# A change to a kernel

A Trainium2 kernel in raw Bass. Each change is traced through the code before it is run; then its result is given, and at the end why.

## The inputs

From the reference program:

~~~python
kernel_name = 'mk_hybrid_d1_jaxref_r8_02cb15'
~~~

The reference program's inputs, by name, type and shape:

~~~text
L0_attn_a_x: float32 [2, 1024, 256]
L0_attn_a_w_qkv: float32 [256, 288]
L0_attn_a_b_qkv: float32 [288]
L0_attn_a_w_fc: float32 [256, 256]
L0_attn_a_b_fc: float32 [256]
L0_attn_b_Wq: float32 [256, 256]
L0_attn_b_Wk: float32 [256, 256]
L0_attn_b_Wv: float32 [256, 256]
L0_attn_b_Wo: float32 [256, 256]
L0_ffn_w12: float32 [8, 256, 256]
L0_ffn_w3: float32 [8, 256, 128]
L0_ffn_router_w: float32 [8, 256]
L0_ffn_expert_bias: float32 [8]
L0_ffn_sw1: float32 [1024, 256]
L0_ffn_sw2: float32 [1024, 256]
L0_ffn_sw3: float32 [256, 1024]
~~~

## The kernel

This version passes the check below. Parts that the changes do not touch are left out, as marked.

~~~python
from contextlib import ExitStack
import numpy as np
import concourse.bass as bass
from concourse import mybir
F32 = mybir.dt.float32
F32R = mybir.dt.float32r
BF16 = mybir.dt.bfloat16
U16 = mybir.dt.uint16
U32 = mybir.dt.uint32
ACT = mybir.ActivationFunctionType
ALU = mybir.AluOpType
AX = mybir.AxisListType
NB, N, E = 2, 1024, 256
H, D = 16, 16
P = 128
T = NB * N
TT = T // P
CH = 512
NCH = T // CH
TC = CH // P
KE = E // P
G = H // 4
STEPS = NB * G
QT = N // P
HALF = QT // 2
NEXP = 8
UNITS = 16
FS = UNITS * NCH
EPS = 1e-5
NEG = -1e30
ROWS = 96
ALIBI = 6
PRODUCTS = [(0, 0), (1, 0), (2, 0), (0, 1), (1, 1), (0, 2)]
RUNS = [(0, 3), (3, 5), (5, 6)]
SBANKS = 3
KM_BANKS = (0, 1, 2)
SU_BANKS = (3, 6, 7)
def score_units():
    units = []
    for qt in range(QT):
        if qt >= HALF:
            units += [(qt, 0, j, 1, CH, False) for j in range(4)]
        width = P * (qt % HALF + 1)
        share = min(4, CH // width)
        units += [(qt, qt // HALF, j, share, width, True) for j in range(0, 4, share)]
    return units
SU = score_units()
NSU = len(SU) + 1
QUADS = [(kt, part) for kt in range(QT) for part in range(kt // HALF, 2)]
PIECES = 4 * len(QUADS)
LAST_QUAD = (QUADS.index((HALF - 1, 0)), QUADS.index((QT - 1, 1)))
def queries(q):
    kt, part = QUADS[q]
    return max(CH * part, P * kt), CH * (part + 1)
def last_quad(S, q):
    kt, part = QUADS[q]
    same = [n for n, (k, a) in enumerate(QUADS) if a == part and k % 2 == kt % 2]
    at = same.index(q)
    n = len(QUADS) * S + same[at - 1] - (len(QUADS) if at == 0 else 0)
    return n if n >= 0 else None
# ... lines 61 to 74 left out
FC_BEHIND = {10 + 3 * t: t for t in range(QT)}
PV_LAG = 2
PV_BEHIND = 1
INVERT_AT, DIVIDE_AT = (3, 21), (14, 34)
QKV = [[("kv", 0), ("q", 0), ("q", 1)],
       [("q", 0), ("q", 1), ("k", 0), ("k", 1), ("v", 0), ("v", 1)]]
SPLIT = [3, 4]
STATS_AT = (5, 7)
PBUFS = 6
def qkv_index(l, c, m):
    return (l and NCH * len(QKV[0])) + len(QKV[l]) * c + m
def split_index(l, c, m):
    return (l and NCH * SPLIT[0]) + SPLIT[l] * c + m
def turns(l, s):
    return (l and len(range(s % SBANKS, STEPS, SBANKS))), s // SBANKS + 1
def wait(eng, sem, count):
    if not isinstance(count, int) or count > 0:
        eng.wait_ge(sem, count)
def split_product(pe, out, terms):
    for n, (lh, ll, rh, rl) in enumerate(terms):
        pe.matmul(out, lh, rh, start=n == 0, stop=False)
        pe.matmul(out, ll, rh, start=False, stop=False)
        last = pe.matmul(out, lh, rl, start=False, stop=n == len(terms) - 1)
    return last
def program(nc, x, w_a, b_a, fc_a, b_fc, w_b, fc_b, w_units, router, ebias, iota, consts, slopes, krows, out):
    x_v = x.rearrange("b (t p) e -> p (b t) e", p=P)
    out_v = out.rearrange("b (t p) e -> p (b t) e", p=P)
    w_a_v = w_a.rearrange("(k p) m -> p k m", p=P)
    w_b_v = w_b.rearrange("(k p) m -> p k m", p=P)
    router_v = router.rearrange("(k p) m -> p k m", p=P)
    q_parts = [nc.dram_tensor(f"q_parts{l}", (NB, 3, D, H, N), BF16).ap() for l in range(2)]
    inverses = nc.dram_tensor("inverses", (2 * STEPS, 2, 4, CH), F32).ap()
    k_parts = [nc.dram_tensor(f"k_parts{l}", (NB, 3, D, (1, H)[l], N), BF16).ap() for l in range(2)]
    with ExitStack() as ctx:
        def sb(name, shape, dt):
            return ctx.enter_context(nc.sbuf_tensor(name, shape, dt))
        def sem(name):
            return ctx.enter_context(nc.semaphore(name))
        xs = sb("xs", [P, TT, E], F32)
        st = sb("st", [P, TT, 6], F32)
        mv = sb("mv", [P, TT, 2], F32)
        ve = sb("ve", [P, TT], F32)
        rstd = sb("rstd", [P, TT], F32)
        zero = sb("zero", [P, 1], F32)
        mhalf = sb("mhalf", [P, TC], F32)
        cst = sb("cst", [P, 3, P], F32)
        ident = cst[:, 0, :]
        cstb = sb("cstb", [P, 3, P], BF16)
        identb, mask_q, mask_k = cstb[:, 0, :], cstb[:, 1, :], cstb[:, 2, :]
        bias_a = sb("bias_a", [P, 3], F32)
        wraw = sb("wraw", [P, KE, 768], F32)
        wp_h, wp_l = (sb(f"wp_{n}", [P, KE, 768], F32R) for n in "hl")
        wfc = sb("wfc", [P, G // 2, E], F32)
        bias_fc = sb("bias_fc", [P, E], F32)
        rt_h, rt_l = (sb(f"rt_{n}", [P, KE, P], F32R) for n in "hl")
        vp = sb("vp", [P, TT, H, 32], F32)
        ebb = sb("ebb", [P, NEXP], F32)
        iota8 = sb("iota8", [P, NEXP], F32)
        comb = sb("comb", [P, TT, UNITS], F32)
        mc = sb("mc", [P, 2, 4, QT], F32)
        mab = sb("mab", [P, 2, 2, 4, HALF], F32)
        nmx = sb("nmx", [32, 2, 3, P], BF16)
        nmr = sb("nmr", [32, P], F32)
        xn = sb("xn", [P, 2, TC, E], F32)
        ou = sb("ou", [P, N], F32)
        sums = sb("sums", [32, 2, 2, CH // 8], F32)
        kb = 1024
        size = [32 * kb, 32 * kb, 48 * kb]
        base = [((nc.sbuf_base + 63) // 64) * 64]
        for n in size:
            base.append(base[-1] + n)
        ctx.enter_context(nc.sbuf_tensor("arena", [P, base[-1] - nc.sbuf_base], mybir.dt.uint8))
        def region(r, plan):
            at, found = base[r], []
            for name, shape, dt in plan:
                found.append(nc.alloc_sbuf_tensor_at(name, shape, dt, offset=at))
                at += int(np.prod(shape[1:])) * (2 if dt == BF16 else 4)
            assert at <= base[r] + size[r], (name, at - base[r])
            return found
        (pt,) = region(0, [("pt", [P, 2, 4, N], F32)])
        xt_h, xt_l = region(0, [(f"xt_{n}", [P, KE, T], F32R) for n in "hl"])
        ot, inv = region(1, [("ot", [P, G // 2, T], F32), ("inv", [P, 2, N], F32)])
        yb, yr, hml = region(1, [("yb", [P, 2, CH], F32), ("yr", [P, 2, CH], F32), ("hml", [P, PBUFS, 3, CH], BF16)])
        sg8, sc, sel, eq0, eq1, top, idx, idf, ssum = region(1, [
            ("sg8", [NEXP, NCH, CH], F32), ("sc", [P, TT, NEXP], F32), ("sel", [P, TT, NEXP], F32),
            ("eq0", [P, TT, NEXP], F32), ("eq1", [P, TT, NEXP], F32), ("top", [P, TT, 8], F32),
            ("idx", [P, TT, 8], U32), ("idf", [P, TT, 2], F32), ("ssum", [P, 2, TT], F32)])
        qs, ks = region(2, [(f"{n}s", [P, SBANKS, 4, N], BF16) for n in "qk"])
        wr, = region(2, [("wr", [P, 2, 768], F32)])
        wu_h, wu_l = (nc.alloc_sbuf_tensor_at(f"wu_{n}", [P, 2, 768], F32R, offset=base[2] + (6 + 6 * m) * kb)
                      for m, n in enumerate("hl"))
        hf, sg = (nc.alloc_sbuf_tensor_at(n, [P, 2, CH], F32, offset=base[2] + (18 + 4 * m) * kb)
                  for m, n in enumerate(("hf", "sg")))
        hh, hl = (nc.alloc_sbuf_tensor_at(n, [P, 2, CH], F32R, offset=base[2] + (26 + 4 * m) * kb)
                  for m, n in enumerate(("hh", "hl")))
        st_ps = [ctx.enter_context(nc.psum_tensor(f"st_ps{n}", [P, N], F32)) for n in range(2)]
        o_ps = ctx.enter_context(nc.psum_tensor("o_ps", [P, N], F32))
        su_ps = [ctx.enter_context(nc.psum_tensor(f"su_ps{n}", [P, CH], F32)) for n in range(2)]
        bank = [st_ps[0][:, 0:CH], st_ps[0][:, CH:N], st_ps[1][:, 0:CH], st_ps[1][:, CH:N],
                o_ps[:, 0:CH], o_ps[:, CH:N], su_ps[0][:, :], su_ps[1][:, :]]
        x_in = [sem(f"x_in{c}") for c in range(NCH)]
        bias_in, router_in, inv_zeroed, bias_added = (sem(n) for n in ("bias_in", "router_in", "inv_zeroed", "bias_added"))
        const_in, wraw_in, wfc_in, unit_in = sem("const_in"), sem("wraw_in"), sem("wfc_in"), [sem("unit_in0"), sem("unit_in1")]
        const_ready, w_split, unit_split, ones_set = sem("const_ready"), sem("w_split"), sem("unit_split"), sem("ones_set")
        ln_stats, ln_aggr, ln_var, ln_rstd, xn_done = (sem(n) for n in ("ln_stats", "ln_aggr", "ln_var", "ln_rstd", "xn_done"))
        tr_done, xth_done, xtl_done = sem("tr_done"), sem("xth_done"), sem("xtl_done")
        qkv_done, evac_done, vt_done, vc_done = sem("qkv_done"), sem("evac_done"), sem("vt_done"), sem("vc_done")
        high_done, rest_done, mid_done, parts_done = (sem(n) for n in ("high_done", "rest_done", "mid_done", "parts_done"))
        parts_out = [sem(f"parts_out{n}") for n in range(PBUFS)]
        stk_in = [sem(f"stk_in{n}") for n in range(SBANKS)]
        max_in = [sem(f"max_in{n}") for n in range(SBANKS)]
        keys_in = [sem("keys_in0"), sem("keys_in1")]
        su_ready, su_used, mc_done, nm_step, nm_done = (sem(n) for n in ("su_ready", "su_used", "mc_done", "nm_step", "nm_done"))
        st_ready, p_ready, pv_done, ou_done, inv_done, ot_done = (
            sem(n) for n in ("st_ready", "p_ready", "pv_done", "ou_done", "inv_done", "ot_done"))
        odd_done = sem("odd_done")
        sums_in, inv_out, inv_in = sem("sums_in"), sem("inv_out"), sem("inv_in")
        fc_done, fc_added = sem("fc_done"), sem("fc_added")
        rt_done, sig_done, rtt_done, rt_used, rt_step, comb_done = (
            sem(n) for n in ("rt_done", "sig_done", "rtt_done", "rt_used", "rt_step", "comb_done"))
        g_ready, u_ready, silu_done, h_done, hh_done, hl_done, down_done, added = (
            sem(n) for n in ("g_ready", "u_ready", "silu_done", "h_done", "hh_done", "hl_done", "down_done", "added"))
        out_sent = sem("out_sent")
        def step_no(l, s):
            return STEPS * l + s
        def stk_count(l, s):
            before, own = turns(l, s)
            return 16 * (len(RUNS) * before + (len(RUNS), 2 * len(RUNS) + 1)[l] * own)
        def max_count(l, s):
            before, own = turns(l, s)
            return 16 * 3 * (before + own)
        def tr_bank(p, c, k):
            i = KE * c + k
            banks = 2 if p % 2 else 4
            return bank[4 - banks + i % banks], i - banks if i >= banks else None
        def batch_parts_out(l, b, n):
            return 16 * len(range(n, split_index(l, NCH // NB * (b + 1), 0), PBUFS))
        block = ctx.enter_context(nc.Block())
        @block.sync
        def _(sp):
            for c in range(NCH):
                sp.dma_start(xs[:, TC * c:TC * c + TC, :], x_v[:, TC * c:TC * c + TC, :]).then_inc(x_in[c], 16)
                if c == 0:
                    sp.dma_start(cst[:, :, :], consts).then_inc(const_in, 16)
                    sp.dma_start(wraw[:, :, 0:3 * P], w_a_v).then_inc(wraw_in, 16)
                    sp.dma_start(bias_a[:, :], b_a).then_inc(bias_in, 16)
            sp.dma_start(ebb[:, :], ebias.partition_broadcast(P)).then_inc(router_in, 16)
            sp.dma_start(iota8[:, :], iota).then_inc(router_in, 16)
            sp.dma_start(bias_fc[:, :], b_fc.partition_broadcast(P)).then_inc(wfc_in, 16)
            sp.dma_start(wfc[:, :, :], fc_a).then_inc(wfc_in, 16)
            sp.wait_ge(w_split, 2)
            sp.dma_start(wraw[:, :, 0:P], router_v).then_inc(wraw_in, 16)
            def send_parts(l, c):
                for m in range(SPLIT[l]):
                    kind, mt = QKV[l][m]
                    n = split_index(l, c, m)
                    sp.wait_ge(parts_done, n + 1)
                    parts = q_parts if kind == "q" else k_parts
                    b, late = divmod(c, NCH // NB)
                    dst = parts[l][b].rearrange("t d h n -> (d h) t n")
                    rows = D if kind == "kv" else P
                    sp.dma_start(dst[rows * mt:rows * mt + rows, :, CH * late:CH * late + CH],
                                 hml[0:rows, n % PBUFS, :, :]).then_inc(parts_out[n % PBUFS], 16)
            def load_stack(l, s):
                b, g = divmod(s, G)
                r = s % SBANKS
                if s >= SBANKS:
                    sp.wait_ge(st_ready, PIECES * (step_no(l, s - SBANKS) + 1))
                for first, end in RUNS:
                    for stack, parts in ((qs, q_parts), (ks, k_parts))[:1 + l]:
                        if parts is q_parts:
                            src = parts[l][b, 0:end - first, :, 4 * g:4 * g + 4, :]
                        else:
                            pk = PRODUCTS[first][1]
                            src = parts[l][b, pk:pk + 1, :, 4 * g:4 * g + 4, :].to_broadcast([end - first, D, 4, N])
                        sp.dma_start(stack[D * first:D * end, r, :, :], src).then_inc(stk_in[r], 16)
                if l:
                    sp.dma_start(qs[ROWS:ROWS + ALIBI, r, :, :].bitcast(U16),
                                 slopes[:, 4 * g:4 * g + 4, :]).then_inc(stk_in[r], 16)
            def load_key_rows():
                sp.dma_start(ks[ROWS:ROWS + ALIBI + 3, :, :, :].rearrange("p r j n -> p (r j) n").bitcast(U16),
                             krows.unsqueeze(1).to_broadcast([ALIBI + 3, 4 * SBANKS, N])).then_inc(keys_in[0], 16)
            def load_keys(b):
                for first, end in RUNS:
                    pk = PRODUCTS[first][1]
                    sp.dma_start(ks[D * first:D * end, b, 0, :],
                                 k_parts[0][b, pk:pk + 1, :, 0, :].to_broadcast([end - first, D, N])).then_inc(keys_in[b], 16)
                sp.dma_start(ks[ROWS:ROWS + 3, b, 0, :].bitcast(U16), krows[ALIBI:, :]).then_inc(keys_in[b], 16)
            def send_maxima(l, s):
                r, S = s % SBANKS, step_no(l, s)
                sp.wait_ge(nm_done, S + 1)
                for part in range(3):
                    row = ROWS + l * ALIBI + part
                    sp.dma_start(qs[row:row + 1, r, :, :], nmx[:, S % 2, part, :]).then_inc(max_in[r], 16)
            def gather_sums(S, part):
                sp.wait_ge(ou_done, 2 * S + part + 1)
                sp.dma_start(sums[:, 0, part, :], ou[D * (1 - S % 2):P:32, CH * part:CH * part + CH]).then_inc(sums_in, 16)
            def spread_inverses(S, part):
                sp.wait_ge(inv_done, 2 * S + part + 1)
                sp.dma_start(inverses[S, part], sums[:, 1, part, :]).then_inc(inv_out, 16)
                sp.wait_ge(inv_out, 16 * (2 * S + part + 1))
                if S % STEPS == 0 and part == 0:
                    sp.wait_ge(inv_zeroed, S // STEPS + 1)
                for j in range(4):
                    row = 32 * j + D * (S % 2)
                    sp.dma_start(inv[row:row + D, S % 2, CH * part:CH * part + CH],
                                 inverses[S, part, j].partition_broadcast(D)).then_inc(inv_in, 16)
            def attention(l):
                if l:
                    sp.wait_ge(added, TC * FS)
                    load_key_rows()
                for b in range(NB):
                    for c in range(NCH // NB * b, NCH // NB * (b + 1)):
                        send_parts(l, c)
                    for n in range(PBUFS):
                        sp.wait_ge(parts_out[n], batch_parts_out(l, b, n))
                    if l == 0:
                        load_keys(b)
                    if b == 0:
                        load_stack(l, 0)
                    else:
                        for s in range(1, SBANKS):
                            load_stack(l, s)
                if l == 0:
                    sp.wait_ge(w_split, 4)
                    sp.dma_start(wraw[:, :, :], w_b_v).then_inc(wraw_in, 16)
                send_maxima(l, 0)
                for s in range(STEPS):
                    S = step_no(l, s)
                    if s:
                        spread_inverses(S - 1, 0)
                        gather_sums(S - 1, 1)
                    if s >= 1 and s + 2 < STEPS:
                        load_stack(l, s + 2)
                    if s:
                        spread_inverses(S - 1, 1)
                    gather_sums(S, 0)
                    if s + 1 < STEPS:
                        send_maxima(l, s + 1)
                S = step_no(l, STEPS - 1)
                spread_inverses(S, 0)
                sp.wait_ge(st_ready, PIECES * STEPS * (l + 1))
                for u in range(2):
                    sp.dma_start(wr[:, u, :], w_units[u]).then_inc(unit_in[u], 16)
                gather_sums(S, 1)
                spread_inverses(S, 1)
                if l == 0:
                    sp.wait_ge(fc_done, TT // 2)
                    sp.dma_start(wfc[:, :, :], fc_b).then_inc(wfc_in, 16)
            def experts(f):
                with sp.Fori(1, UNITS // 2) as i:
                    for u in range(2):
                        sp.wait_ge(unit_split, 2 * (UNITS * f) + 4 * i + 2 * u - 2)
                        sp.dma_start(wr[:, u, :], w_units[2 * i + u]).then_inc(unit_in[u], 16)
            attention(0)
            experts(0)
            attention(1)
            experts(1)
            for c in range(NCH):
                sp.wait_ge(added, TC * (2 * FS - NCH + c + 1))
                sp.dma_start(out_v[:, TC * c:TC * c + TC, :], xs[:, TC * c:TC * c + TC, :]).then_inc(out_sent, 16)
            sp.wait_ge(out_sent, 16 * NCH)
        @block.gpsimd
        def _(pool):
            pool.memset(mhalf[:, :], -0.5).then_inc(ones_set, 1)
            pool.memset(zero[:, :], 0.0).then_inc(ones_set, 1)
            pool.memset(comb[:, :, :], 1.0).then_inc(ones_set, 1)
            def rstds(p, first=0, end=NCH):
                for c in range(first, end):
                    t = slice(TC * c, TC * c + TC)
                    pool.wait_ge(ln_aggr, TT * p + TC * (c + 1))
                    pool.tensor_scalar(ve[:, t], mv[:, t, 1], EPS, None, ALU.add).then_inc(ln_var, 1)
                    pool.wait_ge(ln_var, NCH * p + c + 1)
                    pool.tensor_tensor(rstd[:, t], ve[:, t], mhalf[:, :], ALU.pow).then_inc(ln_rstd, 1)
            def last_parts(l):
                for y in range(split_index(l, 0, 0), split_index(l, NCH, 0)):
                    pool.wait_ge(mid_done, y + 1)
                    pool.tensor_tensor(hml[:, y % PBUFS, 2, :], yr[:, y % 2, :], hml[:, y % PBUFS, 1, :], ALU.subtract).then_inc(parts_done, 1)
            def zero_inverses(l):
                for n in range(PBUFS):
                    pool.wait_ge(parts_out[n], batch_parts_out(l, NB - 1, n))
                pool.memset(inv[:, :, :], 0.0).then_inc(inv_zeroed, 1)
            def add_bias():
                pool.wait_ge(wfc_in, 32)
                for t in range(TT):
                    pool.wait_ge(xn_done, t + 1)
                    pool.tensor_tensor(xs[:, t, :], xs[:, t, :], bias_fc[:, :], ALU.add).then_inc(bias_added, 1)
            def split_weights(n, hi, lo, m):
                if n:
                    pool.wait_ge(wraw_in, 16 * (n + 1))
                    pool.tensor_copy(hi, wraw[:, :, 0:m]).then_inc(w_split, 1)
                pool.wait_ge(w_split, 2 * n + 1)
                pool.tensor_tensor(lo, wraw[:, :, 0:m], hi.bitcast(F32), ALU.subtract).then_inc(w_split, 1)
            def split_unit(f, u, i):
                n = UNITS * f + 2 * i + u
                pool.wait_ge(unit_in[u], 16 * (UNITS // 2 * f + i + 1))
                if not isinstance(i, int):
                    pool.wait_ge(down_done, 4 * n - 4)
                pool.tensor_tensor(wu_h[:, u, :], wr[:, u, :], zero[:, :].to_broadcast([P, 768]), ALU.subtract).then_inc(unit_split, 1)
                pool.wait_ge(unit_split, 2 * n + 1)
                pool.tensor_tensor(wu_l[:, u, :], wr[:, u, :], wu_h[:, u, :].bitcast(F32), ALU.subtract).then_inc(unit_split, 1)
            def experts(f):
                with pool.Fori(1, UNITS // 2) as i:
                    for u in range(2):
                        split_unit(f, u, i)
            pool.wait_ge(ones_set, 3)
            rstds(0, 0, 1)
            split_weights(0, wp_h[:, :, 0:3 * P], wp_l[:, :, 0:3 * P], 3 * P)
            rstds(0, 1)
            last_parts(0)
            zero_inverses(0)
            split_weights(1, rt_h[:, :, :], rt_l[:, :, :], P)
            pool.wait_ge(qkv_done, NCH * len(QKV[0]))
            split_weights(2, wp_h[:, :, :], wp_l[:, :, :], 768)
            add_bias()
            rstds(1, 0, 2)
            split_unit(0, 0, 0)
            split_unit(0, 1, 0)
            rstds(1, 2)
            experts(0)
            rstds(2)
            last_parts(1)
            zero_inverses(1)
            rstds(3, 0, 2)
            split_unit(1, 0, 0)
            split_unit(1, 1, 0)
            rstds(3, 2)
            experts(1)
        @block.tensor
        def _(pe):
            def transpose_chunk(p, c):
                pe.wait_ge(xn_done, TT * p + TC * (c + 1))
                for k in range(KE):
                    out_b, before = tr_bank(p, c, k)
                    if before is not None:
                        pe.wait_ge(xtl_done, KE * NCH * p + before + 1)
                    for t in range(TC):
                        last = pe.transpose(out_b[:, P * t:P * t + P], xn[:, c % 2, t, P * k:P * k + P], ident)
                    last.then_inc(tr_done, 1)
            def qkv(l):
                transpose_chunk(2 * l, 0)
                transpose_chunk(2 * l, 1)
                pe.wait_ge(w_split, 2 + 4 * l)
                if l:
                    pe.wait_ge(added, TC * FS)
                for c in range(NCH):
                    pe.wait_ge(xtl_done, KE * (NCH * 2 * l + c + 1))
                    tok = slice(CH * c, CH * c + CH)
                    for m, (kind, mt) in enumerate(QKV[l]):
                        n = qkv_index(l, c, m)
                        out_b = bank[4 + n % 4]
                        wait(pe, evac_done, n - 3)
                        if l == 0 and (n - 4) >= 0 and (n - 4) % 3 == 0:
                            pe.wait_ge(vc_done, (n - 4) // 3 + 1)
                        if kind == "v":
                            for t in range(2):
                                tt = TC * c + 2 * mt + t
                                ts = slice(P * tt, P * tt + P)
                                last = split_product(pe, out_b[:, E * t:E * t + E], [
                                    (xt_h[:, k, ts], xt_l[:, k, ts], wp_h[:, k, 2 * E:], wp_l[:, k, 2 * E:]) for k in range(KE)])
                        else:
                            col = P * (m if l == 0 else {"q": 0, "k": 2}[kind] + mt)
                            last = split_product(pe, out_b, [
                                (wp_h[:, k, col:col + P], wp_l[:, k, col:col + P], xt_h[:, k, tok], xt_l[:, k, tok])
                                for k in range(KE)])
                        last.then_inc(qkv_done, 1)
                    if l == 0:
                        n = qkv_index(l, c, 0)
                        pe.wait_ge(evac_done, n + 1)
                        for t in range(TC):
                            last = pe.transpose(bank[4 + n % 4][:, 32 * t:32 * t + 32],
                                                yb[0:32, split_index(l, c, 0) % 2, P * t:P * t + P], ident[0:32, 0:32])
                        last.then_inc(vt_done, 1)
                    if c + 2 < NCH:
                        transpose_chunk(2 * l, c + 2)
            def key_stack(l, s):
                return (lambda j: ks[:, s // G, 0, :]) if l == 0 else (lambda j: ks[:, s % SBANKS, j, :])
            def query_major(l, s, u):
                qt, half, j0, share, width, diagonal = SU[u]
                n = NSU * step_no(l, s) + u
                if u == 0:
                    pe.wait_ge(stk_in[s % SBANKS], stk_count(l, s))
                    if l == 0 and s == G:
                        pe.wait_ge(keys_in[1], 16 * (len(RUNS) + 1))
                out_b = bank[SU_BANKS[n % len(SU_BANKS)]]
                wait(pe, su_used, n - len(SU_BANKS) + 1)
                rows = ROWS + l * ALIBI
                for a in range(share):
                    c0 = a * width
                    last = pe.matmul(out_b[:, c0:c0 + width], qs[0:rows, s % SBANKS, j0 + a, P * qt:P * qt + P],
                                     key_stack(l, s)(j0 + a)[0:rows, CH * half:CH * half + width],
                                     start=True, stop=not diagonal)
                    if diagonal:
                        last = pe.matmul(out_b[:, c0 + width - P:c0 + width], identb, mask_q, start=False, stop=True)
                last.then_inc(su_ready, 1)
            def transpose_maxima(l, s):
                S = step_no(l, s)
                n = NSU * S + NSU - 1
                pe.wait_ge(mc_done, S + 1)
                pe.wait_ge(su_used, n - len(SU_BANKS) + 1)
                pe.transpose(bank[SU_BANKS[n % len(SU_BANKS)]][0:32, 0:P], mc[:, S % 2, :, :].rearrange("p j t -> p (j t)"), ident).then_inc(su_ready, 1)
            def key_major(l, s, q, j):
                n = PIECES * step_no(l, s) + 4 * q + j
                if q == 0 and j == 0:
                    pe.wait_ge(max_in[s % SBANKS], max_count(l, s))
                wait(pe, p_ready, n - len(KM_BANKS) + 1)
                rows = ROWS + l * ALIBI + 3
                kt, part = QUADS[q]
                lo, hi = queries(q)
                diagonal = lo == P * kt
                last = pe.matmul(bank[KM_BANKS[n % len(KM_BANKS)]][:, lo - CH * part:hi - CH * part], key_stack(l, s)(j)[0:rows, P * kt:P * kt + P],
                                 qs[0:rows, s % SBANKS, j, lo:hi], start=True, stop=not diagonal)
                if diagonal:
                    last = pe.matmul(bank[KM_BANKS[n % len(KM_BANKS)]][:, lo - CH * part:lo - CH * part + P], identb, mask_k, start=False, stop=True)
                last.then_inc(st_ready, 1)
            def values(l, s, q):
                S = step_no(l, s)
                b, g = divmod(s, G)
                kt, part = QUADS[q]
                if kt == 0:
                    wait(pe, ou_done, 2 * S - 1 + part)
                pe.wait_ge(p_ready, PIECES * S + 4 * q + 4)
                lo, hi = queries(q)
                for j in range(4):
                    last = pe.matmul(o_ps[32 * j:32 * j + 32, lo:hi], vp[:, QT * b + kt, 4 * g + j if l else 4 * (g % 2), :],
                                     pt[:, kt % 2, j, lo:hi], start=kt == 0,
                                     stop=kt == (QT if part else HALF) - 1)
                last.then_inc(pv_done, 1)
            def attention(l):
                pe.wait_ge(evac_done, qkv_index(l, NCH - 1, len(QKV[l]) - 1) + 1)
                if l == 0:
                    pe.wait_ge(vc_done, NCH)
                pe.wait_ge(keys_in[0], 16 * (len(RUNS) + 1 + l))
                for u in range(NSU - 1):
                    query_major(l, 0, u)
                transpose_maxima(l, 0)
                for ahead, u in UNITS_BEFORE:
                    query_major(l, ahead, u)
                for n in range(PIECES * STEPS):
                    s, piece = divmod(n, PIECES)
                    q, j = divmod(piece, 4)
                    key_major(l, s, q, j)
                    if j == PV_BEHIND and n // 4 >= PV_LAG:
                        values(l, *divmod(n // 4 - PV_LAG, len(QUADS)))
                    for ahead, u in UNITS_BEHIND[n]:
                        if u < len(SU):
                            query_major(l, ahead, u)
                        else:
                            transpose_maxima(l, ahead)
                    if s == STEPS - 1 and piece in FC_BEHIND:
                        output_projection(l, FC_BEHIND[piece])
                for q in range(len(QUADS) - PV_LAG, len(QUADS)):
                    values(l, STEPS - 1, q)
            def output_projection(l, tt):
                n, t = divmod(TT * l + tt, 2)
                if tt == 0:
                    pe.wait_ge(wfc_in, 16 * (l + 2))
                    pe.wait_ge(su_used, NSU * STEPS * (l + 1))
                if tt in (0, QT, QT + HALF):
                    pe.wait_ge(ot_done, 2 * STEPS * l + {0: 2 * G, QT: 2 * STEPS - 1, QT + HALF: 2 * STEPS}[tt])
                if t == 0 and tt >= 4:
                    pe.wait_ge(fc_added, n - 1)
                for i in range(G // 2):
                    last = pe.matmul(bank[6 + n % 2][:, E * t:E * t + E], ot[:, i, P * tt:P * tt + P], wfc[:, i, :],
                                     start=i == 0, stop=i == G // 2 - 1)
                if t:
                    last.then_inc(fc_done, 1)
            def route(f, c):
                if c == 0:
                    pe.wait_ge(w_split, 4)
                    pe.wait_ge(ou_done, 2 * STEPS * (f + 1))
                if c == 2:
                    pe.wait_ge(fc_added, TT // 2 * (f + 1))
                pe.wait_ge(xtl_done, KE * (NCH * (2 * f + 1) + c + 1))
                tok = slice(CH * c, CH * c + CH)
                split_product(pe, bank[4 + c], [(rt_h[:, k, :], rt_l[:, k, :], xt_h[:, k, tok], xt_l[:, k, tok])
                                                for k in range(KE)]).then_inc(rt_done, 1)
            def transpose_scores(f, c):
                pe.wait_ge(sig_done, NCH * f + c + 1)
                for t in range(TC):
                    last = pe.transpose(bank[4 + c][:, NEXP * t:NEXP * t + NEXP], sg8[:, c, P * t:P * t + P], ident[0:NEXP, 0:NEXP])
                last.then_inc(rtt_done, 1)
            def between(l):
                p = 2 * l + 1
                for c in range(2):
                    transpose_chunk(p, c)
                    output_projection(l, QT + 2 * c)
                    output_projection(l, QT + 2 * c + 1)
                up(l, 0, 0)
                route(l, 0)
                route(l, 1)
                transpose_chunk(p, 2)
                for tt in range(QT + HALF, TT):
                    output_projection(l, tt)
                route(l, 2)
                transpose_chunk(p, 3)
                route(l, 3)
                up(l, 0, 1)
                for c in range(NCH):
                    transpose_scores(l, c)
            def up(f, i, e):
                s = FS * f + 8 * i + e
                u, c = divmod(e, NCH)
                tok = slice(CH * c, CH * c + CH)
                if c == 0:
                    pe.wait_ge(unit_split, 2 * (UNITS * f + 2 * i + u + 1))
                wait(pe, h_done, s - 1)
                for a, ready in enumerate((g_ready, u_ready)):
                    split_product(pe, bank[2 * (e % 2) + a], [
                        (wu_h[:, u, E * a + P * k:E * a + P * k + P], wu_l[:, u, E * a + P * k:E * a + P * k + P],
                         xt_h[:, k, tok], xt_l[:, k, tok]) for k in range(KE)]).then_inc(ready, 1)
            def down(f, i, e):
                s = FS * f + 8 * i + e
                u, c = divmod(e, NCH)
                pe.wait_ge(hl_done, s + 1)
                wait(pe, added, TC * (s - 1))
                for t in range(TC):
                    ts = slice(P * t, P * t + P)
                    last = split_product(pe, bank[4 + 2 * (e % 2) + t // 2][:, E * (t % 2):E * (t % 2) + E], [
                        (hh[:, e % 2, ts], hl[:, e % 2, ts], wu_h[:, u, 2 * E:], wu_l[:, u, 2 * E:])])
                last.then_inc(down_done, 1)
            def experts(f):
                for e in range(8):
                    if e > 1:
                        up(f, 0, e)
                    if e == 0:
                        pe.wait_ge(rt_used, NCH * (f + 1))
                    else:
                        down(f, 0, e - 1)
                with pe.Fori(1, UNITS // 2) as i:
                    for e in range(8):
                        up(f, i, e)
                        if e:
                            down(f, i, e - 1)
                        else:
                            down(f, i - 1, 7)
                down(f, UNITS // 2 - 1, 7)
            pe.wait_ge(const_ready, 3)
            pe.wait_ge(ones_set, 4)
            for l in range(2):
                qkv(l)
                attention(l)
                between(l)
                experts(l)
        @block.scalar
        def _(act):
            def x_hi(p, c):
                for k in range(KE):
                    n = KE * (NCH * p + c) + k
                    act.wait_ge(tr_done, n + 1)
                    act.copy(xt_h[:, k, CH * c:CH * c + CH], tr_bank(p, c, k)[0]).then_inc(xth_done, 1)
            def qkv(l):
                x_hi(2 * l, 0)
                x_hi(2 * l, 1)
                for c in range(NCH):
                    for m, (kind, mt) in enumerate(QKV[l]):
# ... lines 631 to 647 left out
                        wait(act, rest_done, y - 1)
                        if l == 0 and m == 2:
                            act.wait_ge(vt_done, c + 1)
                        act.activation(yb[:, y % 2, :], src, ACT.Identity, **bias).then_inc(evac_done, 1)
                    if c + 2 < NCH:
                        x_hi(2 * l, c + 2)
            def attention(l):
                def take_output(S, part):
                    act.wait_ge(pv_done, len(QUADS) * S + 1 + LAST_QUAD[part])
                    wait(act, ot_done, 2 * S + part - 1)
                    act.copy(ou[:, CH * part:CH * part + CH], o_ps[:, CH * part:CH * part + CH]).then_inc(ou_done, 1)
                for s in range(STEPS):
                    S = step_no(l, s)
                    for n in range(PIECES):
                        q, j = divmod(n, 4)
                        kt, part = QUADS[q]
                        lo, hi = queries(q)
                        i = PIECES * S + n
                        act.wait_ge(st_ready, i + 1)
                        if last_quad(S, q) is not None:
                            act.wait_ge(pv_done, last_quad(S, q) + 1)
                        act.activation(pt[:, kt % 2, j, lo:hi], bank[KM_BANKS[i % len(KM_BANKS)]][:, lo - CH * part:hi - CH * part], ACT.Exp,
                                       scale=1 / np.sqrt(D)).then_inc(p_ready, 1)
                        if s and n == 4 * PV_LAG - 1:
                            take_output(S - 1, 1)
                        if n == 4 * (LAST_QUAD[0] + PV_LAG + 1) - 1:
                            take_output(S, 0)
                take_output(step_no(l, STEPS - 1), 1)
            def route(f, first, end):
                for c in range(first, end):
                    act.wait_ge(rt_done, NCH * f + c + 1)
                    act.activation(sg8[:, c, :], bank[4 + c][0:NEXP, :], ACT.Sigmoid).then_inc(sig_done, 1)
            def hidden(f, i, e):
                s = FS * f + 8 * i + e
                act.wait_ge(g_ready, s + 1)
                wait(act, h_done, s - 1)
                act.activation(sg[:, e % 2, :], bank[2 * (e % 2)], ACT.Silu).then_inc(silu_done, 1)
                act.wait_ge(h_done, s + 1)
                wait(act, down_done, s - 1)
                act.copy(hh[:, e % 2, :], hf[:, e % 2, :]).then_inc(hh_done, 1)
            def experts(f):
                for e in range(8):
                    hidden(f, 0, e)
                with act.Fori(1, UNITS // 2) as i:
                    for e in range(8):
                        hidden(f, i, e)
# ... lines 694 to 703 left out
            for l in range(2):
                qkv(l)
                attention(l)
                for c in range(3):
                    x_hi(2 * l + 1, c)
# ... lines 709 to 713 left out
        def _(dve):
            def stats(p, c):
                if p == 0:
                    dve.wait_ge(x_in[c], 16)
                elif p % 2:
                    dve.wait_ge(fc_added, TT // 2 * (p // 2) + 2 * (c + 1))
                else:
                    dve.wait_ge(added, TC * (FS * (p // 2) - NCH + c + 1))
                for t in range(TC * c, TC * c + TC):
                    dve.bn_stats(st[:, t, :], xs[:, t, :]).then_inc(ln_stats, 1)
                for t in range(TC * c, TC * c + TC):
                    dve.wait_ge(ln_stats, TT * p + t + 1)
                    dve.bn_aggr(mv[:, t, :], st[:, t, :]).then_inc(ln_aggr, 1)
            def normalise(p, c):
                dve.wait_ge(ln_rstd, NCH * p + c + 1)
                wait(dve, tr_done, KE * (NCH * p + c - 1))
                for t in range(TC):
                    tt = TC * c + t
                    dve.tensor_scalar(xn[:, c % 2, t, :], xs[:, tt, :], mv[:, tt, 0:1], rstd[:, tt:tt + 1],
                                      ALU.subtract, ALU.mult).then_inc(xn_done, 1)
            def lows(p, c):
                for k in range(KE):
                    n = KE * (NCH * p + c) + k
                    dve.wait_ge(xth_done, n + 1)
                    dve.tensor_tensor(xt_l[:, k, CH * c:CH * c + CH], tr_bank(p, c, k)[0],
                                      xt_h[:, k, CH * c:CH * c + CH].bitcast(F32), ALU.subtract).then_inc(xtl_done, 1)
            def split(l, c, m):
                y = split_index(l, c, m)
                dve.wait_ge(evac_done, qkv_index(l, c, m) + 1)
                dve.wait_ge(high_done, y + 1)
                wait(dve, parts_done, y - 1)
                dve.tensor_tensor(yr[:, y % 2, :], yb[:, y % 2, :], hml[:, y % PBUFS, 0, :], ALU.subtract).then_inc(rest_done, 1)
                dve.wait_ge(rest_done, y + 1)
                dve.tensor_copy(hml[:, y % PBUFS, 1, :], yr[:, y % 2, :]).then_inc(mid_done, 1)
            def split_chunk(l, c):
                for m in range(SPLIT[l]):
                    split(l, c, m)
                if l == 0:
                    n = qkv_index(l, c, 0)
                    dve.wait_ge(vt_done, c + 1)
                    src = bank[4 + n % 4][:, 0:32 * TC].rearrange("p (t m) -> p t m", m=32)[:, :, D:32]
                    dve.tensor_copy(vp[:, TC * c:TC * c + TC, 0, 0:D], src)
                    dve.tensor_copy(vp[:, TC * c:TC * c + TC, 4, D:32], src).then_inc(vc_done, 1)
# ... lines 757 to 775 left out
            def maximum(l, s, u):
                qt, half, j0, share, width, _ = SU[u]
                S = step_no(l, s)
                n = NSU * S + u
                dve.wait_ge(su_ready, n + 1)
                if qt < HALF:
                    to = mc[:, S % 2, j0:j0 + share, qt]
                else:
                    to = mab[:, S % 2, half, j0:j0 + share, qt - HALF]
                dve.tensor_reduce(to, bank[SU_BANKS[n % len(SU_BANKS)]][:, 0:share * width].rearrange("p (j k) -> p j k", j=share),
                                  AX.X, ALU.max).then_inc(su_used, 1)
            def maxima_parts(l, s):
                S = step_no(l, s)
# ... lines 789 to 801 left out
            def invert(S, part):
                dve.wait_ge(sums_in, 16 * (2 * S + part + 1))
                dve.reciprocal(sums[:, 1, part, :], sums[:, 0, part, :]).then_inc(inv_done, 1)
            def divide(l, s, part):
                b, g = divmod(s, G)
                n0 = N * b + CH * part
                half = slice(CH * part, CH * part + CH)
                dve.wait_ge(inv_in, 64 * (2 * step_no(l, s) + part + 1))
                own = ot[:, g // 2, n0:n0 + CH]
                if g % 2 == 0:
                    dve.tensor_tensor(own, ou[:, half], inv[:, 0, half], ALU.mult).then_inc(ot_done, 1)
                else:
                    n = 2 * (STEPS // 2 * l + s // 2) + part
                    dve.tensor_tensor(ou[:, half], ou[:, half], inv[:, 1, half], ALU.mult).then_inc(odd_done, 1)
                    dve.wait_ge(odd_done, n + 1)
                    dve.tensor_tensor(own, own, ou[:, half], ALU.add).then_inc(ot_done, 1)
            def attention(l):
                for u in range(NSU - 1):
                    maximum(l, 0, u)
                maxima_parts(l, 0)
                for s in range(STEPS):
                    if s + 1 < STEPS:
                        for u in range(NSU - 1):
                            for part in range(2):
                                if s and u == INVERT_AT[part]:
                                    invert(step_no(l, s - 1), part)
                                if s and u == DIVIDE_AT[part]:
                                    divide(l, s - 1, part)
                            maximum(l, s + 1, u)
                        maxima_parts(l, s + 1)
                invert(step_no(l, STEPS - 2), 0)
                divide(l, STEPS - 2, 0)
                invert(step_no(l, STEPS - 2), 1)
            def add_projection(l, q):
                n = TT // 2 * l + q
                dve.wait_ge(fc_done, n + 1)
                if l == 0 and q == 0:
                    dve.wait_ge(bias_added, TT)
                pair = xs[:, 2 * q:2 * q + 2, :].rearrange("p t e -> p (t e)")
                dve.tensor_tensor(pair, bank[6 + n % 2], pair, ALU.add).then_inc(fc_added, 1)
            def between(l):
# ... lines 843 to 851 left out
                normalise(p, 1)
                invert(step_no(l, STEPS - 1), 0)
                divide(l, STEPS - 1, 0)
                lows(p, 0)
                add_projection(l, 4)
                invert(step_no(l, STEPS - 1), 1)
                lows(p, 1)
                add_projection(l, 5)
# ... lines 860 to 872 left out
                def shape(ap):
                    return ap.unsqueeze(2).to_broadcast([P, TT, NEXP])
# ... lines 875 to 908 left out
            def hidden(f, i, e):
                s = FS * f + 8 * i + e
                a = e % 2
                dve.wait_ge(silu_done, s + 1)
                dve.wait_ge(u_ready, s + 1)
                wait(dve, hl_done, s - 1)
                dve.tensor_tensor(hf[:, a, :], bank[2 * a + 1], sg[:, a, :], ALU.mult).then_inc(h_done, 1)
                dve.wait_ge(hh_done, s + 1)
                dve.tensor_tensor(hl[:, a, :], hf[:, a, :], hh[:, a, :].bitcast(F32), ALU.subtract).then_inc(hl_done, 1)
            def add(f, i, e):
                s = FS * f + 8 * i + e
                u, c = divmod(e, NCH)
                dve.wait_ge(down_done, s + 1)
                wait(dve, added, TC * (s - NCH + 1))
                for t in range(TC):
                    tt = TC * c + t
                    col = 2 * i + u
                    dve.scalar_tensor_tensor(xs[:, tt, :], bank[4 + 2 * (e % 2) + t // 2][:, E * (t % 2):E * (t % 2) + E],
                                             comb[:, tt, bass.ds(col, 1)], xs[:, tt, :], ALU.mult, ALU.add).then_inc(added, 1)
            def experts(f):
                for e in range(8):
                    hidden(f, 0, e)
                    if e:
                        add(f, 0, e - 1)
                    route(f, e)
                last = UNITS // 2 - 1
                with dve.Fori(1, last) as i:
                    for e in range(8):
                        hidden(f, i, e)
                        if e:
                            add(f, i, e - 1)
                        else:
                            add(f, i - 1, 7)
                for e in range(8):
                    hidden(f, last, e)
                    add(f, last if e else last - 1, (e - 1) % 8)
                    if f == 0 and e in STATS_AT:
                        stats(2, STATS_AT.index(e))
                if f == 0:
                    normalise(2, 0)
                add(f, UNITS // 2 - 1, 7)
            for l in range(2):
                qkv(l)
                attention(l)
                between(l)
                experts(l)
def parts_of(a):
    found = []
    for _ in range(3):
        bits = a.astype(np.float32).view(np.uint32) & 0xFFFF0000
        found.append((bits >> 16).astype(np.uint16))
        a = a - bits.view(np.float32)
    return found
# ... lines 962 to 977 left out
def kernel(**inputs):
    import concourse.bacc as bacc
    from concourse.bass_utils import run_bass_kernel_spmd
    def get(name):
        return np.asarray(inputs["L0_" + name])
    w_qkv, b_qkv = get("attn_a_w_qkv"), get("attn_a_b_qkv")
    def by_dim(w):
        return w.reshape(-1, H, D).transpose(0, 2, 1).reshape(w.shape)
    w_a = np.concatenate([w_qkv[:, E:], w_qkv[:, :P - 2 * D], by_dim(w_qkv[:, :E])], 1)
    b_a = np.concatenate([b_qkv[E:], b_qkv[:P - 2 * D], by_dim(b_qkv[:E])]).reshape(3, P).T
    def fc_rows(w):
        return w.reshape(G // 2, 2, 4, D, E).transpose(2, 1, 3, 0, 4).reshape(P, G // 2, E)
# ... lines 990 to 993 left out
    def unit_weights(gate, upw, down):
        def rows(w):
            return w.T.reshape(KE, P, P).transpose(1, 0, 2).reshape(P, E)
        return np.concatenate([rows(gate), rows(upw), down.T], 1)
# ... lines 998 to 1008 left out
    args = [nc.dram_tensor(k, v.shape, mybir.dt.from_np(v.dtype), kind="ExternalInput").ap() for k, v in arrays.items()]
    args.append(nc.dram_tensor("out_dram", (NB, N, E), F32, kind="ExternalOutput").ap())
# ... lines 1011 to 1014 left out
~~~

## The check

Each version is built for the chip and then run in the instruction-level simulator with its race detector on. The run must end, and the outputs must be finite and agree with the reference within bounds. A version can fail by a data race, a semaphore race, a deadlock, NaN or inf, wrong values, a read of memory that it has not written, or a refusal by the build. The simulator fills memory that was never written with NaN and refuses most reads of bytes that still belong to an earlier tile.

## Change 1, to the kernel above

~~~diff
--- before.py
+++ after.py
@@ -266,19 +266,6 @@
                 for part in range(3):
                     row = ROWS + l * ALIBI + part
                     sp.dma_start(qs[row:row + 1, r, :, :], nmx[:, S % 2, part, :]).then_inc(max_in[r], 16)
-            def gather_sums(S, part):
-                sp.wait_ge(ou_done, 2 * S + part + 1)
-                sp.dma_start(sums[:, 0, part, :], ou[D * (1 - S % 2):P:32, CH * part:CH * part + CH]).then_inc(sums_in, 16)
-            def spread_inverses(S, part):
-                sp.wait_ge(inv_done, 2 * S + part + 1)
-                sp.dma_start(inverses[S, part], sums[:, 1, part, :]).then_inc(inv_out, 16)
-                sp.wait_ge(inv_out, 16 * (2 * S + part + 1))
-                if S % STEPS == 0 and part == 0:
-                    sp.wait_ge(inv_zeroed, S // STEPS + 1)
-                for j in range(4):
-                    row = 32 * j + D * (S % 2)
-                    sp.dma_start(inv[row:row + D, S % 2, CH * part:CH * part + CH],
-                                 inverses[S, part, j].partition_broadcast(D)).then_inc(inv_in, 16)
             def attention(l):
                 if l:
                     sp.wait_ge(added, TC * FS)
@@ -300,24 +287,13 @@
                     sp.dma_start(wraw[:, :, :], w_b_v).then_inc(wraw_in, 16)
                 send_maxima(l, 0)
                 for s in range(STEPS):
-                    S = step_no(l, s)
-                    if s:
-                        spread_inverses(S - 1, 0)
-                        gather_sums(S - 1, 1)
                     if s >= 1 and s + 2 < STEPS:
                         load_stack(l, s + 2)
-                    if s:
-                        spread_inverses(S - 1, 1)
-                    gather_sums(S, 0)
                     if s + 1 < STEPS:
                         send_maxima(l, s + 1)
-                S = step_no(l, STEPS - 1)
-                spread_inverses(S, 0)
                 sp.wait_ge(st_ready, PIECES * STEPS * (l + 1))
                 for u in range(2):
                     sp.dma_start(wr[:, u, :], w_units[u]).then_inc(unit_in[u], 16)
-                gather_sums(S, 1)
-                spread_inverses(S, 1)
                 if l == 0:
                     sp.wait_ge(fc_done, TT // 2)
                     sp.dma_start(wfc[:, :, :], fc_b).then_inc(wfc_in, 16)
@@ -354,6 +330,30 @@
                 for n in range(PBUFS):
                     pool.wait_ge(parts_out[n], batch_parts_out(l, NB - 1, n))
                 pool.memset(inv[:, :, :], 0.0).then_inc(inv_zeroed, 1)
+            def gather_sums(S, part):
+                pool.wait_ge(ou_done, 2 * S + part + 1)
+                pool.dma_start(sums[:, 0, part, :], ou[D * (1 - S % 2):P:32, CH * part:CH * part + CH]).then_inc(sums_in, 16)
+            def spread_inverses(S, part):
+                pool.wait_ge(inv_done, 2 * S + part + 1)
+                pool.dma_start(inverses[S, part], sums[:, 1, part, :]).then_inc(inv_out, 16)
+                pool.wait_ge(inv_out, 16 * (2 * S + part + 1))
+                if S % STEPS == 0 and part == 0:
+                    pool.wait_ge(inv_zeroed, S // STEPS + 1)
+                for j in range(4):
+                    row = 32 * j + D * (S % 2)
+                    pool.dma_start(inv[row:row + D, S % 2, CH * part:CH * part + CH],
+                                 inverses[S, part, j].partition_broadcast(D)).then_inc(inv_in, 16)
+            def attention(l):
+                for s in range(STEPS):
+                    S = step_no(l, s)
+                    if s:
+                        gather_sums(S - 1, 1)
+                        spread_inverses(S - 1, 1)
+                    gather_sums(S, 0)
+                    if s + 1 < STEPS:
+                        spread_inverses(S, 0)
+                pool.wait_ge(sums_in, 16 * (2 * step_no(l, STEPS - 1) + 1))
+                gather_sums(step_no(l, STEPS - 1), 1)
             def add_bias():
                 pool.wait_ge(wfc_in, 32)
                 for t in range(TT):
@@ -387,18 +387,24 @@
             pool.wait_ge(qkv_done, NCH * len(QKV[0]))
             split_weights(2, wp_h[:, :, :], wp_l[:, :, :], 768)
             add_bias()
+            attention(0)
             rstds(1, 0, 2)
+            spread_inverses(step_no(0, STEPS - 1), 0)
             split_unit(0, 0, 0)
+            spread_inverses(step_no(0, STEPS - 1), 1)
+            rstds(1, 2)
             split_unit(0, 1, 0)
-            rstds(1, 2)
             experts(0)
             rstds(2)
             last_parts(1)
             zero_inverses(1)
+            attention(1)
             rstds(3, 0, 2)
+            spread_inverses(step_no(1, STEPS - 1), 0)
             split_unit(1, 0, 0)
+            spread_inverses(step_no(1, STEPS - 1), 1)
+            rstds(3, 2)
             split_unit(1, 1, 0)
-            rstds(3, 2)
             experts(1)
         @block.tensor
         def _(pe):
~~~

### Trace

1. The diff, in order.
   - SP loses `gather_sums` and `spread_inverses` (`sums`, `ou`, `inverses`, `inv`; `ou_done`, `inv_done`, `inv_zeroed`, `sums_in`, `inv_out`, `inv_in`).
   - SP's `attention` keeps `load_stack`, `send_maxima`, the `wr` loads and the `fc_b` load.
   - Pool gains both helpers and an `attention(l)` with its own order, plus a wait `sums_in >= 16*(2*S+1)` before the final gather.
   - Pool's main sequence calls `attention(0)` after `add_bias` and `attention(1)` after `zero_inverses(1)`. The last step's spreads are placed among `rstds`, and `split_unit(f, 1, 0)` moves behind `rstds(.., 2)`.

2. Constants: STEPS = 8. `QUADS` has 8 + 4 = 12 entries, so PIECES = 48. Pool's order in layer 0 is:
   - s=0: gather(0,0), spread(0,0).
   - s=1: gather(0,1), spread(0,1), gather(1,0), spread(1,0).
   - s=4: gather(3,1), spread(3,1), gather(4,0), spread(4,0).
   - s=7: gather(6,1), spread(6,1), gather(7,0) without a spread.
   - Then `sums_in >= 240` and gather(7,1).

   Every pair occurs once; (7,0) and (7,1) are spread after `rstds(1, 0, 2)` and after `split_unit(0, 0, 0)`.

3. Do two gathers share `sums_in` in flight? In steps 0 to 6, gather(S,1) follows spread(S,0), which waits `inv_done >= 2S+1`, and `invert` had waited `sums_in` first. For S=7 no spread lies between, but the added wait for 240 = 16*15 does the job. DVE's `invert(7,0)` also needs 240, and gather(7,1) starts only once 240 stands. The Trainium skill warns that two DMAs in flight on one semaphore can blur the count; here the first has fully landed.

4. Is `sums` overwritten too early? gather(7,1) writes `sums[:, 0, 1, :]`, last read by `invert(6,1)`, and Pool has waited `inv_done >= 14` in spread(6,1). `invert(7,0)` writes `sums[:, 1, 0, :]`, last read by the spread(6,0) DMA, finished through `inv_out >= 208` before gather(7,0). gather(8,0) comes after spread(7,0) and spread(7,1), so `inv_done` 16 has been seen. All slots are ordered.

5. `ou`: ACT's `take_output(S, part)` waits `ot_done >= 2S+part-1`, the divide of step S-1 on that half. That divide waits `inv_in`, which follows `inv_done`, `sums_in` and the gather's landing. An odd `divide`, which writes `ou` itself, stands behind the same chain.

6. `inv` and `inv_in`: could spread(S,1) fill the count that `divide(S,0)` waits for, 64*(2S+1)? Spread(S,1) needs `inv_done` 2S+2. In DVE order `invert(S,1)` at u=21 follows `divide(S,0)` at u=14; at the tail `divide(6,0)` precedes `invert(6,1)`, and in `between`, `divide(7,0)` precedes `invert(7,1)`. No mixing. The memset of `inv` is now on the same engine as the DMA, and the wait `inv_zeroed >= S // STEPS + 1` was carried across: 1 at S=0, 2 at S=8. The DRAM write is waited on through `inv_out` before the four readbacks.

7. Operands: float32 on both sides, SBUF to SBUF, SBUF to DRAM and DRAM to SBUF, with no cast, transpose or PSUM operand. DMAs issued from GpSimd are software-generated and may do this. The source broadcast over D rows is a repeated source, which is allowed. The 4x512 to 32x64 shape pairing is carried over with equal counts of 2048 elements. Each affected DMA semaphore is raised from Pool only.

8. Waits lost by SP: does `load_stack` or `send_maxima` need them? `load_stack(l, 3)` at s=1 waits `st_ready >= 48*(S0+1)`, so slot 0's key-major readers are done; its query-major reads come earlier on PE. `send_maxima(l, 3)` at s=2 follows that wait. At s=6, `send_maxima(l, 7)` uses slot 1, freed by `load_stack(l, 7)` at s=5. In layer 1, slots 1 and 2 were freed of layer 0's stack readers by the `st_ready` wait at the end of layer 0, and of the expert buffers that overlay them by SP's wait `added >= TC * FS`. `max_in[r]` and `stk_in[r]` for s+3 also rise only after step s finished.

9. `nmx[:, S % 2]`: could DVE overwrite it before SP's DMA reads it? `maxima_parts` is partly left out, but it consumes PE's `transpose_maxima`. If step S+1's transpose runs behind step S's pieces (the unit schedule is partly hidden), PE has already waited `max_in` for S, hence for S-1. That chain does not touch the removed waits.

10. `wr` overlays `qs` slot 0: SP still waits `st_ready >= 384` before loading it. `wu_h` and `wu_l` are written after `unit_in`, so behind that too. The `fc_b` load keeps `fc_done >= 8`.

11. Deadlock at the start: Pool reaches `attention(0)` after `wraw_in >= 48`, `qkv_done >= 12`, `wfc_in >= 32` and `xn_done >= 16`. The `w_b` load on SP needs `w_split >= 4`, given by `split_weights(1)` earlier on Pool. None of these needs attention output.

12. Deadlock at the tail: gather(7,1) needs `ou_done` 16, so `ot_done` 14 (`divide(6,1)`) and all of PE's attention. PE there runs `output_projection` tt=6, which needs `fc_added` 2. DVE's lines 843-851 are left out. The printed part shows `normalise(1,1)` before `invert(7,0)`, and `stats(1,0)` itself needs `fc_added` 2, so those additions precede the first need of Pool's rstd. `divide(6,1)` sits in the hidden lines; if it came after `normalise(1,0)` a cycle would form, since Pool reaches `rstds(1, ..)` only past gather(7,1). Nothing printed places it there.

13. Next: `rstds(1,0,2)` frees `normalise(1,0)` and `normalise(1,1)`, then `invert(7,0)` gives `inv_done` 15, spread(7,0) and `divide(7,0)` with `ot_done` 15. PE's tt=8..9 proceed, `add_projection(0,4)` runs, and `invert(7,1)` gives 16. Pool meanwhile does `split_unit(0,0,0)`, needing only `unit_in[0]`, then spread(7,1). PE's `up(l,0,0)` needs `unit_split` 2, already given. spread(7,1) precedes `rstds(1,2)`, as it must: chunk 3's stats need `fc_added` 8, whose projections 12..15 need `ot_done` 16.

14. The moved `split_unit(0,1,0)`: chunk 2's rstd is issued before the chunk 3 wait, so `transpose_chunk(p,2)`, which stands before projections 12..15, can run. Unit 1 is first needed by PE at e=4, after `between`. SP's loop waits `unit_split >= 2`, then 4, in unchanged increment order. Layer 1 repeats this with offsets.

15. Weighing: no race or lost count is found in the printed lines. The riskiest new access is gather(7,1) with no spread before it, closed by `pool.wait_ge(sums_in, 16 * (2 * step_no(l, STEPS - 1) + 1))`. The remaining risk is a hang through the hidden place of `divide(6,1)` in `between`. The forecast is a pass.

Verdict before the run: it passes the check (chance of passing: 86 in 100).

### Result

The version passed the check. It also gave the right result on a Trainium2 chip.

## Why change 1 passed

A near version failed with a semaphore race:

~~~text
SemaphoreRace: DVE (I-11537) waits for semaphore $159 sums_in >= 240, which can be met by Pool (I-635) (incremented it to 240) and also by Pool (I-637) (incremented it to 256): on hardware the wait may pass after either.
~~~

From that version to this one:

~~~diff
--- before.py
+++ after.py
@@ -353,4 +353,5 @@
                     if s + 1 < STEPS:
                         spread_inverses(S, 0)
+                pool.wait_ge(sums_in, 16 * (2 * step_no(l, STEPS - 1) + 1))
                 gather_sums(step_no(l, STEPS - 1), 1)
             def add_bias():
~~~

The tail of Pool's `attention` is where this could most easily have broken. On SP, `spread_inverses(S, 0)` stood before the last `gather_sums(S, 1)`. Its wait `inv_done >= 15` came after DVE's `invert(7, 0)`, which had itself waited for `sums_in >= 240`.

The new Pool order issues gather(7,0) and then gather(7,1) with no spread between. Moving spread(7,0) ahead would not help: `invert(7, 0)` is printed after `normalise(p, 1)`, which needs `ln_rstd` from `rstds(1, 0, 2)`, and Pool issues that only after `attention(0)`.

Both gathers raise `sums_in` by 16, to 240 = 16*15 and 256 = 16*16. The wait `ou_done >= 16` shows that the source half is ready, not that the earlier DMA landed. The message names this pair: DVE waits for 240, and Pool's I-635 or I-637 can meet it. The Trainium skill's DMA page gives the rule: two DMAs in flight on one semaphore can fill the count before the first has landed.

The one differing line, `pool.wait_ge(sums_in, 16 * (2 * step_no(l, STEPS - 1) + 1))`, holds back gather(7,1) until 240 stands. In layer 1 it waits for 496 in the same way. For steps 0 to 6, spread(S,0) still separates the two gathers.

The trace in hindsight. The forecast was right. Step 3 decided it: it found that no spread lies between gather(7,0) and gather(7,1) and closed that with the added wait for 240. Steps 9 and 12 rested partly on left-out lines: the unit schedule and `maxima_parts` for `nmx`, and the place of `divide(6,1)` in `between`. The passing simulator run settles that those lines cause no reported hang or race there; the correct result on the chip agrees. Step 6 does not treat `divide(6,1)` against spread(7,0) on `inv_in`, where the divide's place is also unprinted; the pass shows no race reported.

To carry over. When DMAs that share a semaphore move to another queue in a new order, check for each adjacent pair of which some wait counts the first and not the second that the issuer still waits, directly or through a consumer, for the first one's full count before it issues the second.
